# A change to a kernel

A Trainium2 kernel in raw Bass. Each change is traced through the code before it is run; then its result is given, and at the end why.

## The inputs

From the reference program:

~~~python
kernel_name = 'mk_recurrent_d4_jaxref_r8_984bf0'
~~~

The reference program's inputs, by name, type and shape:

~~~text
L0_attn_x: float32 [1, 2048, 128]
L0_attn_Wq: float32 [128, 128]
L0_attn_bq: float32 [128]
L0_attn_Wk: float32 [128, 128]
L0_attn_bk: float32 [128]
L0_attn_Wv: float32 [128, 128]
L0_attn_bv: float32 [128]
L0_attn_Wo: float32 [128, 128]
L0_attn_bo: float32 [128]
L0_ffn_weight: float32 [128, 128]
L0_ffn_aux_weight1: float32 [128, 128]
L0_ffn_aux_weight2: float32 [128, 128]
L0_ffn_bias: float32 [128]
L1_attn_Wq: float32 [128, 128]
L1_attn_bq: float32 [128]
L1_attn_Wk: float32 [128, 128]
L1_attn_bk: float32 [128]
L1_attn_Wv: float32 [128, 128]
L1_attn_bv: float32 [128]
L1_ffn_router_weight: float32 [32, 128]
L1_ffn_e_score_bias: float32 [32]
L1_ffn_gate_up_proj: float32 [32, 128, 128]
L1_ffn_down_proj: float32 [32, 128, 64]
L1_ffn_shared_gate_w: float32 [128, 128]
L1_ffn_shared_up_w: float32 [128, 128]
L1_ffn_shared_down_w: float32 [128, 128]
L2_attn_W_qkv: float32 [384, 128]
L2_attn_b_qkv: float32 [384]
L2_ffn_Wg: float32 [128, 24]
L2_ffn_W1: float32 [24, 128, 512]
L2_ffn_b1: float32 [24, 512]
L2_ffn_W2: float32 [24, 512, 128]
L2_ffn_b2: float32 [24, 128]
L2_ffn_ln_hid_w: float32 [4, 512]
L2_ffn_ln_hid_b: float32 [4, 512]
L2_ffn_ln_out_w: float32 [128]
L2_ffn_ln_out_b: float32 [128]
L3_attn_qw: float32 [128, 128]
L3_attn_kw: float32 [128, 128]
L3_attn_vw: float32 [128, 128]
L3_attn_ow: float32 [128, 128]
L3_ffn_Wr: float32 [128, 8]
L3_ffn_br: float32 [8]
L3_ffn_W1: float32 [8, 128, 512]
L3_ffn_b1: float32 [8, 512]
L3_ffn_W2: float32 [8, 512, 128]
L3_ffn_b2: float32 [8, 128]
~~~

## The kernel

This version passes the check below. Parts that the changes do not touch are left out, as marked.

~~~python
from contextlib import ExitStack
import concourse.bass as bass
import numpy as np
from concourse import mybir
F32, BF16, I32 = mybir.dt.float32, mybir.dt.bfloat16, mybir.dt.int32
ALU, ACT, AX = mybir.AluOpType, mybir.ActivationFunctionType, mybir.AxisListType
T = 2048
D = 128
P = 128
NT = T // P
BLK = 512
NB = T // BLK
TPB = BLK // P
HEADS = 16
HD = D // HEADS
PARTS = 3
PRODUCTS = (3, 3, 1)
STK = sum(PRODUCTS) * HD
HALF = 64
# ... lines 20 to 30 left out
        self.engine, self.sem, self.n = engine, sem, 0
# ... lines 32 to 35 left out
class Stage:
# ... lines 37 to 40 left out
    def __exit__(self, *said):
        done = self.ctx.__exit__(*said)
# ... lines 43 to 45 left out
    def sb(self, name, shape, dt=F32):
        return self.ctx.enter_context(self.nc.sbuf_tensor(f"{self.tag}_{name}", list(shape), dt))
    def ps(self, name, shape, dt=F32):
        return self.ctx.enter_context(self.nc.psum_tensor(f"{self.tag}_{name}", list(shape), dt))
    def sem(self, name):
        sem = self.nc.alloc_semaphore(f"{self.tag}_{name}")
        self.sems.append(sem)
        return sem
# ... lines 54 to 62 left out
def load_constants(nc, K, A):
    with Stage(nc, "load") as S:
# ... lines 65 to 70 left out
        def _(sp):
            for dst, src in first:
                sp.dma_start(dst, src).then_inc(loaded, 16)
            for dst, n in ((K.squares, "squares"), (K.narrow, "narrow")):
                sp.dma_start(dst[:], A[n]).then_inc(K.weights_loaded, 16)
# ... lines 76 to 78 left out
        def _(dve):
# ... lines 80 to 86 left out
            dve.tensor_copy(K.ident_low[:, :], K.ident[HALF:P, :]).then_inc(made, 1)
            dve.tensor_scalar(K.neg_below_low[:, :], masks[HALF:P, 1, :], NEG, None, ALU.mult).then_inc(made, 1)
class Norm:
    def __init__(self, K, S, layer, pT):
        self.K, self.layer, self.pT = K, layer, pT
        self.mv = S.sb("norm_mv", [P, NT, 2])
        self.var, self.rstd, self.tmp = (S.sb(f"norm_{n}", [P, NT]) for n in ("var", "rstd", "tmp"))
        self.order, self.normed, self.turned, self.kept = (
            S.sem(f"norm_{n}") for n in ("order", "normed", "turned", "kept"))
    def act(self, act):
        for c in range(NB):
            act.wait_ge(self.turned, c + 1)
            act.activation(self.K.xnT[:, c * BLK:(c + 1) * BLK], self.pT[:, c % 2, :], ACT.Copy).then_inc(self.kept, 1)
    def dve(self, dve):
        K, mv = self.K, self.mv
# ... lines 102 to 111 left out
        for t in range(NT):
            dve.tensor_scalar(K.xn[:, t, :], K.x[:, t, :], mv[:, t, 0:1], self.rstd[:, t:t + 1],
                              ALU.subtract, ALU.mult).then_inc(self.normed, 1)
    def pe_turn(self, pe, c):
        if c >= 2:
            pe.wait_ge(self.kept, c - 1)
# ... lines 118 to 121 left out
    def pe(self, pe, block):
        for c in range(NB + 1):
            if c < NB:
                self.pe_turn(pe, c)
            if c >= 1:
                pe.wait_ge(self.kept, c)
                block(c - 1)
class Top1Routing:
    def __init__(self, nc, K, S, logits_bank, places_bank):
        E, SH = L3_E, [P, NT, L3_E]
        self.K = K
# ... lines 133 to 139 left out
        self.routed, self.exp_ready, self.exped, self.order, self.picked, self.located, self.counted = (
            S.sem(f"route_{n}") for n in ("routed", "exp_ready", "exped", "order", "picked", "located", "counted"))
# ... lines 142 to 160 left out
    def dve_step(self, dve, i):
        K, E, SH = self.K, L3_E, [P, NT, L3_E]
# ... lines 163 to 182 left out
        if i == 2:
# ... lines 184 to 186 left out
            chain(dve.scalar_tensor_tensor(cand, hit, float(4 * E), iota, ALU.mult, ALU.add))
# ... lines 188 to 190 left out
        if i == 3:
            dve.wait_ge(self.located, 1)
            chain(dve.tensor_copy(self.count[:, :, :], self.counts))
            for e in range(E):
                last = dve.tensor_tensor_scan(self.through[:, :, e], self.count[:, :, e], self.none[:, :], 0.0,
                                              ALU.add, ALU.add)
            chain(last)
        if i == 4:
# ... lines 199 to 203 left out
            chain(dve.tensor_tensor_scan(self.end[:, :], self.tiles_of[:, :], self.none[:, 0:E], 0.0, ALU.add, ALU.add))
            chain(dve.tensor_tensor(self.start[:, :], self.end[:, :], self.tiles_of[:, :], ALU.subtract))
        if i == 5:
            chain(dve.tensor_tensor(base, self.through[:, :, :], self.count[:, :, :], ALU.subtract))
            chain(dve.scalar_tensor_tensor(base, self.start[:, :].unsqueeze(1).broadcast_to(SH), float(P), base,
                                           ALU.mult, ALU.add))
            dve.tensor_tensor(base, base, self.within, ALU.add).then_inc(self.counted, 1)
# ... lines 211 to 216 left out
            SB = [P, L3_TILES, E]
            chain(dve.tensor_tensor(self.behind[:, :, :], K.iota[:, 0:L3_TILES].unsqueeze(2).broadcast_to(SB),
                                    self.end[:, :].unsqueeze(1).broadcast_to(SB), ALU.is_ge))
            chain(dve.reduce_sum(self.expert[:, :], self.behind[:, :, :], AX.X))
            chain(dve.tensor_scalar(self.expert[:, :], self.expert[:, :], float(E - 1), None, ALU.min))
            dve.tensor_copy(K.tile_expert[:, :], self.expert[:, :])
# ... lines 223 to 229 stand in the diff
        pv = S.ps("pv", [P, 2, BLK])
        norm = Norm(K, S, layer, pv)
        swp = S.sb("swp", [P, 2, BLK]) if rope else None
# ... lines 233 to 240 stand in the diff
        ones_in = S.sem("ones_in")
# ... lines 242 to 254 stand in the diff
                sp.dma_start(dst, src).then_inc(sem, 16)
            if rope:
                sp.wait_ge(K.rope_loaded, 32)
            for dst, src, sem in loads:
                sp.dma_start(dst, src).then_inc(sem, 16)
            for w in range(2):
                for a, done in enumerate((hi, mid, lo)):
                    sp.wait_ge(done, NB * (w + 1))
# ... lines 263 to 278 stand in the diff
                w, b = divmod(n, NB)
                cols = slice(b * BLK, (b + 1) * BLK)
                if n == 0:
                    pe.wait_ge(K.weights_loaded, WEIGHT_LOADS)
                    if rope:
                        pe.wait_ge(scaled_q, 2)
                if n >= 4:
                    pe.wait_ge(whole, n - 3)
                mm = pe.matmul(pq[:, n % 4, :], w_qk[w], K.xnT[:, cols], start=True, stop=True)
                if rope:
                    if n >= 2:
                        pe.wait_ge(whole, n - 1)
                    mm = pe.matmul(ps_swap[:, n % 2, :], w_swapped[w], K.xnT[:, cols], start=True, stop=True)
                mm.then_inc(projected, 1)
                if rope and n == PLACES_AT:
                    routing.pe_places(pe)
            early = 2 if rope else NB
            norm.pe(pe, lambda b: project(b) if b < early else None)
            if rope:
                routing.pe_logits(pe)
            for n in range(early, N):
                project(n)
            if rope:
                pe.wait_ge(routing.counted, 1)
            for t in range(NT if rope else 0):
                if t % TPB == 0 and t >= 2 * TPB:
                    pe.wait_ge(vkept, t // TPB - 1)
                mm = pe.matmul(pv[:, t // TPB % 2, t % TPB * P:(t % TPB + 1) * P], K.xnT[:, t * P:(t + 1) * P],
                               wv, start=True, stop=True)
                if t % TPB == TPB - 1:
                    mm.then_inc(vproj, 1)
# ... lines 310 to 312 left out
        def _(act):
            if rope:
                act.wait_ge(K.weights_loaded, WEIGHT_LOADS)
                for i, w in enumerate((wq, rope[0])):
                    act.mul(scaled[:, i, :], w, scale).then_inc(scaled_q, 1)
            norm.act(act)
            if not rope:
                act.wait_ge(K.weights_loaded, WEIGHT_LOADS)
                act.mul(bias[:, :], bq, scale).then_inc(scaled_q, 1)
                act.wait_ge(scaled_q, 1)
            for n in range(N + 1):
                w, b = divmod(n, NB)
# ... lines 325 to 342 stand in the diff
                for c in range(NB):
# ... lines 344 to 355 stand in the diff
                w, b = divmod(n, NB)
                cols = slice(b * BLK, (b + 1) * BLK)
                dve.wait_ge(projected, n + 1)
                chain(dve.tensor_tensor(swp[:, n % 2, :], ps_swap[:, n % 2, :], rope[3][:, cols], ALU.mult))
                if n >= 4:
                    dve.wait_ge(hi, n - 3)
                chain(dve.tensor_tensor(full[:, n % 4, :], pq[:, n % 4, :], rope[2][:, cols], ALU.mult))
                dve.tensor_tensor(full[:, n % 4, :], full[:, n % 4, :], swp[:, n % 2, :], ALU.add).then_inc(whole, 1)
            if rope:
                turn(0)
            for n in range(N + 1):
                if rope and n + 1 < N:
                    turn(n + 1)
                if n < N:
                    w, b = divmod(n, NB)
# ... lines 371 to 384 stand in the diff
                            routing.dve_step(dve, i)
def query_loads(K, h):
    yield 0, 2 * PARTS * HD, K.parts[0][h].rearrange("a d t -> (a d) t").unsqueeze(0).broadcast_to([2, PARTS * HD, T])
    yield 2 * PARTS * HD, STK, K.parts[0][h, 0]
def key_loads(K, h):
    for part, n in enumerate(PRODUCTS):
        at = sum(PRODUCTS[:part]) * HD
        yield at, at + n * HD, K.parts[1][h, part].unsqueeze(0).broadcast_to([n, HD, T])
def first_queries(K, causal):
# ... lines 394 to 404 stand in the diff
    runs = []
    if causal:
        units = [[piece(u, b) for b in range(NB)] for u in range(4)]
        units += [[piece(u + 8, 3, True)] + [piece(u, b) for b in (1, 2, 3)] for u in range(4, 8)]
        units += [[piece(u, 3, True), piece(u, 2, True), piece(u + 1, 2), piece(u + 1, 3)] for u in (8, 10)]
    else:
        units = [[piece(u, b) for b in range(NB)] for u in range(NT)]
    for i in range(NT):
        hi = (i + 1) * P if causal else T
        blocks = [(b, min(BLK, hi - b * BLK)) for b in range(NB) if b * BLK < hi]
        each = 1 if causal else 2
        for k in range(0, len(blocks), each):
            runs.append((i, blocks[k:k + each], causal and k + each >= len(blocks)))
    return units, runs
def attention_heads(nc, K, layer, causal, scatter=None, spread=()):
    units, runs = causal_plan(causal)
    NU, ITEMS = len(units), len(runs)
    chunks = [(u, k) + piece for u, pieces in enumerate(units) for k, piece in enumerate(pieces)]
    NC = len(chunks)
    first_chunk = [NB * u for u in range(NU + 2)]
    ROUND = 3
    SLACK = 2
    LEAD = SLACK + (ITEMS * 2 // 5 if causal else ITEMS // 4)
    EVEN = 550
    FILLED, RING, SUMS = (3, 3, 2) if causal else (4, 3, 1)
    before = [sum(len(blocks) for _, blocks, _ in runs[:j]) for j in range(ITEMS + 1)]
    BLOCKS = before[-1]
    load = [EVEN + sum(c1 - c0 for _, _, c0, c1, _ in pieces) for pieces in units]
    upto = [round(ITEMS * sum(load[:u]) / sum(load)) for u in range(NU + 1)]
# ... lines 434 to 438 left out
    with Stage(nc, f"heads{layer}") as S:
        qs = [K.first_q] + [S.sb(f"qs{i}", [P, T], BF16) for i in range(1, ROUND)]
        ks = [K.first_k] + [S.sb(f"ks{i}", [P, T], BF16) for i in range(1, ROUND)]
# ... lines 442 to 446 left out
        left, warm = S.sb("left", [P, NT]), S.sb("warm", [P, 1])
        if causal:
# ... lines 449 to 454 left out
        preset, scored, exped, filled, taken, splitting, split, rows_in, v_in, used, ot_kept, zeroed = (
            S.sem(n) for n in ("preset", "scored", "exped", "filled", "taken", "splitting", "split", "rows_in", "v_in",
                               "used", "ot_kept", "zeroed"))
        v_preset, masked_set = S.sem("v_preset"), S.sem("masked_set")
        feed = None if causal else FirstFeedForward(K, S, pS, probs)
        divide = None if causal else Denominators(K, S, ot[(HEADS - 1) % ROUND][:, 0, :])
        ones_set = [None] + [S.sem(f"ones_set{i}") for i in range(1, ROUND)]
        stacked = [K.first_loaded[causal]] + [S.sem(f"stacked{i}") for i in range(1, ROUND)]
# ... lines 463 to 469 stand in the diff
            for h in range(HEADS):
                one_head(h // ROUND, h % ROUND)
        def exists(p, c):
            return not isinstance(p, int) or ROUND * p + c < HEADS
        def place(p, c, n):
            return n + (1 if n >= TURN_AT and exists(p, c + 1) else 0)
        def load_stacks(p, c):
            h = ROUND * p + c
            for half in (0, HALF):
                for row, end, src in query_loads(K, h):
                    yield qs[c % ROUND][half + row:half + end, :], src, stacked[c % ROUND]
                for row, end, src in key_loads(K, h):
                    yield ks[c % ROUND][half + row:half + end, :], src, stacked[c % ROUND]
        def split_max(queue, g):
            queue.wait_ge(splitting, 4 * g + 1)
            if g > 0:
                queue.wait_ge(rows_in, 16 * PARTS * g)
            queue.tensor_copy(max_parts[:, 0, :], neg_max[:, :]).then_inc(splitting, 1)
            queue.wait_ge(splitting, 4 * g + 2)
            queue.tensor_tensor(left[:, :], neg_max[:, :], max_parts[:, 0, :], ALU.subtract).then_inc(splitting, 1)
            queue.wait_ge(splitting, 4 * g + 3)
            queue.tensor_copy(max_parts[:, 1, :], left[:, :]).then_inc(splitting, 1)
            queue.wait_ge(splitting, 4 * g + 4)
            queue.tensor_tensor(max_parts[:, 2, :], left[:, :], max_parts[:, 1, :], ALU.subtract).then_inc(split, 1)
        def store_sums(queue, h, c, stored):
            for b in range(NB):
                queue.dma_start(K.head_out[h, :, b * BLK:(b + 1) * BLK], ot[c][b * 32:b * 32 + HD + 1, 0, :])\
                     .then_inc(stored, 16)
            for k, b in SECOND:
                queue.dma_start(K.head_more[h, :, (b - 2) * BLK:(b - 1) * BLK], ot[c][k * 32:k * 32 + HD + 1, 1, :])\
                     .then_inc(stored, 16)
        LAST = HEADS - 1
        def store_last(queue, turn):
            queue.wait_ge(ot_kept, LAST + 2)
            kept = ot[LAST % ROUND]
# ... lines 505 to 507 left out
            for dst, src in pieces[turn::2]:
                queue.dma_start(dst, src).then_inc(last_stored, 16)
        @block.sync
        def _(sp):
# ... lines 512 to 515 left out
            def one_head(p, c):
                if exists(p, c + 2):
                    for i, (dst, src, sem) in enumerate(load_stacks(p, c + 2)):
                        sp.wait_ge(scored, EVENTS * (ROUND * p + c) + 2 + 2 * i)
                        sp.dma_start(dst, src).then_inc(sem, 16)
# ... lines 521 to 525 left out
                for dst, src, sem in spread[ROUND * p + c:ROUND * p + c + 1]:
                    sp.dma_start(dst, src).then_inc(sem, 16)
            sp.wait_ge(ones_set[1], 1)
            for dst, src, sem in load_stacks(0, 1):
                sp.dma_start(dst, src).then_inc(sem, 16)
# ... lines 531 to 544 left out
        def _(pool):
            def take_v(p, c):
# ... lines 547 to 549 left out
                pool.tensor_copy(vh[c % ROUND][:, :, 0:HD], K.v[:, :, bass.ds(h * HD, HD)]).then_inc(v_in, 1)
            def one_head(p, c):
# ... lines 552 to 559 left out
                if not causal and exists(p, c + 1):
# ... lines 561 to 571 left out
            for i in range(1, ROUND):
                pool.memset(ks[i][HALF // 2:HALF, :], 1.0).then_inc(ones_set[i], 1)
                pool.wait_ge(ones_set[i], 1)
            for i in range(ROUND):
                pool.memset(vh[i][:, :, HD:VW], 0.0).then_inc(zeroed, 1)
            pool.wait_ge(zeroed, ROUND)
            for i in range(ROUND):
                pool.memset(vh[i][:, :, HD:HD + 1], 1.0).then_inc(v_preset, 1)
# ... lines 580 to 583 left out
            if not causal:
# ... lines 585 to 587 left out
        def _(pe):
            def bank_of(c, j, k):
                return (BLOCKS * c + before[j] + k) % FILLED
            def fill(p, c, j):
                n = BLOCKS * (ROUND * p + c) + before[j + 1]
                i, blocks, _ = runs[j]
# ... lines 594 to 599 stand in the diff
                    rows = slice(HALF, HALF + STK)
                    mm = pe.matmul(pM[:, bank_of(c, j, k), 0:w], qs[c % ROUND][rows, i * P:(i + 1) * P],
                                   ks[c % ROUND][rows, b * BLK:b * BLK + w], start=True, stop=True)
                mm.then_inc(filled, 1)
            def turn(p, c, event):
                e, slot = event
# ... lines 606 to 610 left out
            def score_chunk(p, c, n):
# ... lines 612 to 619 left out
                diag = causal and c0 == u * P
                rows, mask = slice(0, STK + PARTS), slice(0, HALF)
# ... lines 622 to 679 left out
        def _(act):
# ... lines 681 to 685 left out
            def keep_sums(h):
                act.wait_ge(used, NU * (h + 1) + 2)
                act.activation(ot[h % ROUND][:, 0, :], pO[:, 0, :], ACT.Copy).then_inc(ot_kept, 1)
# ... lines 689 to 712 left out
        def _(dve):
            def take(p, c, j):
# ... lines 715 to 717 left out
                at = [(BLOCKS * c + before[j] + k) % FILLED for k in range(len(blocks))]
                if not causal:
                    both = pM[:, at[0]:at[0] + 2, :]
                    dve.reduce_max(run_max[:, i, blocks[0][0] // 2:blocks[0][0] // 2 + 1], both.rearrange("p k c -> p (k c)"),
                                   AX.X).then_inc(taken, 2)
                else:
                    for (b, w), bank in zip(blocks, at):
                        if masked:
                            if BLOCKS * g + before[j] > TPB:
                                dve.wait_ge(taken, BLOCKS * g + before[j] - TPB + 1)
                            dve.tensor_tensor_reduce(masked_out[:, i % TPB, 0:w], pM[:, bank, 0:w], mask_end[:, BLK - w:BLK], 1.0,
                                                     LOWEST, ALU.add, ALU.max, run_max[:, i, b:b + 1]).then_inc(taken, 1)
                            continue
                        dve.reduce_max(run_max[:, i, b:b + 1], pM[:, bank, 0:w], AX.X).then_inc(taken, 1)
                if j < ITEMS - 1:
                    return
                dve.wait_ge(taken, BLOCKS * (g + 1))
# ... lines 735 to 769 left out
class FirstFeedForward:
    STEPS = 4 * NB
    def __init__(self, K, S, ring, probs):
        self.K, self.ring, self.probs = K, ring, probs
        self.ffn, self.ffn_kept, self.tanhed, self.gate_kept, self.bias_gated = (
            S.sem(n) for n in ("ffn", "ffn_kept", "tanhed", "gate_kept", "bias_gated"))
    def pe_step(self, pe, m):
        K, ring = self.K, self.ring.shape[1]
# ... lines 778 to 782 left out
        cols = slice(b * BLK, (b + 1) * BLK)
# ... lines 784 to 786 left out
        else:
            still, w, bias = ((self.probs[1], K.w["L0_ffn_aux_weight2"], K.row["L0_ffn_bias"]),
# ... lines 789 to 795 left out
    def act_all(self, act):
        K, ring = self.K, self.ring.shape[1]
        for m in range(self.STEPS):
            n, b = divmod(m, NB)
            cols = slice(b * BLK, (b + 1) * BLK)
            act.wait_ge(self.ffn, m + 1)
            if n < 2:
                act.activation(self.probs[n][:, cols], self.ring[:, m % ring, :], ACT.Copy).then_inc(self.ffn_kept, 1)
# ... lines 804 to 815 left out
    def pool_gate_bias(self, pool):
        K = self.K
# ... lines 818 to 821 left out
        pool.tensor_tensor(K.x[:, :, :], K.x[:, :, :], K.xn[:, :, :], ALU.add).then_inc(self.bias_gated, 1)
    def pe_done(self, pe):
        pe.wait_ge(self.ffn_kept, self.STEPS)
class Denominators:
    def __init__(self, K, S, last):
        self.K, self.last = K, last
# ... lines 828 to 832 left out
    def sp_others(self, sp):
        K, n, rows = self.K, self.others, slice(0, self.others * HD)
        sp.dma_start(self.packed[rows, :], K.head_out[0:n, HD, :].rearrange("h (c t) -> h c t", c=HD))\
          .then_inc(self.den_in, 16)
        sp.dma_start(K.sums0[rows, :], K.head_out[0:n, 0:HD, :]).then_inc(self.rows_in, 16)
# ... lines 838 to 841 left out
        sp.dma_start(K.inv0[rows, :], K.head_inv[0:n].unsqueeze(1).broadcast_to([n, HD, T])).then_inc(self.rows_in, 16)
    def sp_last(self, sp):
        K, rows = self.K, slice(self.others * HD, P)
# ... lines 845 to 849 left out
    def spread_inverse(self, queue, turn):
        K, rows = self.K, slice(self.others * HD, P)
        queue.wait_ge(self.last_inverted, 1)
# ... lines 853 to 863 left out
def finish_layer0(nc, K):
    with Stage(nc, "finish0") as S:
        sums, inv = K.sums0, K.inv0
        pR = S.ps("pR", [P, NB, BLK])
        scaled, rows, order = (S.sem(n) for n in ("scaled", "rows", "order"))
# ... lines 869 to 880 left out
        def _(dve):
            chain = Chain(dve, order)
            for c in range(NB):
                cols = slice(c * BLK, (c + 1) * BLK)
                dve.wait_ge(K.last_in[c], 32)
                dve.tensor_tensor(sums[:, cols], sums[:, cols], inv[:, cols], ALU.mult).then_inc(scaled, 1)
# ... lines 887 to 896 left out
class Top6Routing:
    def __init__(self, nc, K, A, S):
        E = L1_E
        self.K, self.A = K, A
# ... lines 901 to 906 left out
        (self.routed, self.exp_ready, self.exped, self.order, self.weighed, self.turned, self.comb_kept) = (
            S.sem(f"route_{n}") for n in (
                "routed", "exp_ready", "exped", "order", "weighed", "turned", "comb_kept"))
    def store(self, sp):
        for c in range(2):
            cols = slice(c * T // 2, (c + 1) * T // 2)
            sp.wait_ge(self.comb_kept, c + 1)
            sp.dma_start(self.K.comb1[:, cols], self.combT[:, cols]).then_inc(self.K.comb_stored, 16)
# ... lines 915 to 928 left out
    def dve_keep(self, dve, banks):
        for c in range(2):
            dve.wait_ge(self.turned, c + 1)
            cols = slice(c * T // 2, (c + 1) * T // 2)
            dve.tensor_copy(self.combT[:, cols], banks[0:L1_E, cols]).then_inc(self.comb_kept, 1)
    def dve_step(self, dve, i, bank):
        K, E = self.K, L1_E
        shape = [P, NT, E]
        gates, total, mask, hit = self.gates[:, :, :], self.total[:, :], self.mask[:, :, :], self.hit[:, :, :]
        if i == 0:
# ... lines 939 to 943 left out
            dve.tensor_tensor(self.shifted[:, :, :], logits, self.mx[:, :].unsqueeze(2).broadcast_to(shape),
                              ALU.subtract).then_inc(self.exp_ready, 1)
# ... lines 946 to 976 left out
def attention_row_sums(nc, K, A, layer, wq, wk, wv, bq, bk, bv, loads=()):
    scale = float(np.float32(1.0) / np.sqrt(np.float32(D)))
    with Stage(nc, f"rowsum{layer}") as S:
# ... lines 980 to 985 left out
        (projected, kept, vproj, vkept, scored, maxed, exped, order) = (
            S.sem(n) for n in ("projected", "kept", "vproj", "vkept", "scored", "maxed", "exped", "order"))
# ... lines 988 to 996 left out
        def _(pe):
# ... lines 998 to 1013 left out
            for i in range(NT):
# ... lines 1015 to 1018 left out
                hi = (i + 1) * P
# ... lines 1020 to 1031 left out
        def _(act):
            norm.act(act)
            for n in range(2 * NB):
                w, b = divmod(n, NB)
                act.wait_ge(projected, n + 1)
                act.activation((qT, kT)[w][:, b * BLK:(b + 1) * BLK], pS[w][:, b * BLK:(b + 1) * BLK], ACT.Identity,
                               bias=(bq, bk)[w][:, :]).then_inc(kept, 1)
            for i in range(NT):
                if i == 1:
                    routing.act_exp(act)
                hi = (i + 1) * P
# ... lines 1043 to 1080 left out
def ffn_top6(nc, K):
    with Stage(nc, "top6") as S:
# ... lines 1083 to 1087 left out
        order, opened, gated, mixed, downed, y_kept, y_turned, g_kept, mixing, summing = (S.sem(n) for n in (
# ... lines 1089 to 1215 left out
class Attention2:
    def __init__(self, K, S, banks):
        self.K = K
        self.w_qk, self.b_qk = (K.w["L2_Wq"], K.w["L2_Wk"]), (K.col["L2_bq"], K.col["L2_bk"])
        self.wv, self.bv = K.w["L2_Wv"], K.row["L2_bv"]
        self.scale = float(np.float32(1.0) / np.sqrt(np.float32(D)))
# ... lines 1222 to 1230 left out
            S.sem(n) for n in ("projected", "kept", "vproj", "vkept", "scored", "maxed", "exped", "turned",
                               "turn_kept", "summed", "inverted", "finished", "att_order"))
        self.groups = [i // TPB + 1 for i in ATT_ORDER]
        self.before = [sum(self.groups[:s]) for s in range(NT + 1)]
# ... lines 1235 to 1248 left out
    def act_project(self, act):
        for n in range(2 * NB):
            w, b = divmod(n, NB)
            act.wait_ge(self.projected, n + 1)
            act.activation((self.qT, self.kT)[w][:, b * BLK:(b + 1) * BLK], self.pS[:, b, :], ACT.Identity,
                           bias=self.b_qk[w]).then_inc(self.kept, 1)
# ... lines 1255 to 1261 left out
        K = self.K
# ... lines 1263 to 1314 left out
    def act_exp(self, act, s):
        i = ATT_ORDER[s]
        act.wait_ge(self.maxed, s + 1)
        act.activation(self.probs[s % 2][:, 0:(i + 1) * P], self.scores_row[:, 0:(i + 1) * P], ACT.Exp,
                       bias=self.neg[:, i:i + 1], scale=self.scale, accum_out=self.den[:, i:i + 1])\
# ... lines 1320 to 1341 left out
def layer2(nc, K, A):
    E, H, R, SH = L2_E, L2_H, L2_HALF, [P, NT, L2_E]
    GT = NT // L2_GROUPS
    HALF_TILES = NT // 2
    with Stage(nc, "second") as S:
# ... lines 1347 to 1351 left out
        def part(n):
            return work[:, n * NT * E:(n + 1) * NT * E].rearrange("p (t e) -> p t e", e=E)
        raw, shifted, gates, hit, cand, prod, base = (part(n) for n in range(7))
        chosen, kept = [part(7), part(8)], [part(9), part(10)]
# ... lines 1356 to 1371 left out
        bias, bias_more, sel = S.sb("bias", [R, H + D], BF16), S.sb("bias_more", [R, H + D], BF16), S.sb(
# ... lines 1373 to 1400 left out
        def few_at(j):
            at = j % 2 * L2_AT_ONCE
            return few[:, at:at + L2_AT_ONCE, :]
        X_AT = [0, 1, 2, 3, 4, 5, 6, 7, 4, 5, 6, 7]
        def x_rows_at(j):
            at, rows = X_AT[j], slice(X_AT[j] % 4 * L2_AT_ONCE, (X_AT[j] % 4 + 1) * L2_AT_ONCE)
# ... lines 1407 to 1471 left out
        def _(pe):
# ... lines 1473 to 1504 left out
            def open_tile(n):
                e = n % E
                j, at = divmod(n, L2_AT_ONCE)
# ... lines 1508 to 1520 left out
            for n in range(L2_TILES):
                open_tile(n)
                j, at = divmod(n, L2_AT_ONCE)
# ... lines 1524 to 1563 left out
        def _(act):
# ... lines 1565 to 1576 left out
            for n in range(L2_TILES):
# ... lines 1578 to 1581 left out
                j, at = divmod(n, L2_AT_ONCE)
# ... lines 1583 to 1596 left out
            def keep_y(n):
                j, at = divmod(n, L2_AT_ONCE)
# ... lines 1599 to 1623 left out
        def _(dve):
# ... lines 1625 to 1716 left out
            def combine_out(c):
# ... lines 1718 to 1734 left out
                for t in rows:
                    dve.scalar_tensor_tensor(K.g[:, t, :], y_got[0][:, t, :], rstd[:, t:t + 1], ln_out[:, 1, :],
                                             ALU.mult, ALU.add).then_inc(out_normed, 1)
# ... lines 1738 to 1767 left out
        def _(pool):
# ... lines 1769 to 1776 left out
            def gather(c):
                for t in range(TPB * c, TPB * (c + 1)):
                    if t >= TPB:
                        pool.wait_ge(taken, t - TPB + 1)
# ... lines 1781 to 1830 left out
class Top1Scatter:
    def __init__(self, nc, K):
        self.K, self.scattered = K, nc.alloc_semaphore("scattered3")
        self.listed = nc.alloc_semaphore("listed3")
    def tile(self, pool, t):
        K = self.K
# ... lines 1837 to 1853 left out
        K = self.K
# ... lines 1855 to 1858 left out
def experts_top1(nc, K, out):
    RING, rows, rows_in = L3_RING, K.rows3, K.rows3_in
    with Stage(nc, "experts3") as S:
# ... lines 1862 to 1868 left out
        turned, turn_kept, w1_kept, opened_a, opened_b, rectified_a, rectified_b, closed, kept = (
            S.sem(n) for n in ("turned", "turn_kept", "w1_kept", "opened_a", "opened_b", "rectified_a", "rectified_b",
                               "closed", "kept"))
        sums_in, den_in, inverted, inv_stored, inv_in, scaled, projected, s_kept, order = (
            S.sem(n) for n in ("sums_in", "den_in", "inverted", "inv_stored", "inv_in", "scaled", "projected", "s_kept",
# ... lines 1874 to 1881 left out
        LAST = L3_TILES - 1
        SCALE_AT = 12
# ... lines 1884 to 1898 left out
        def _(pool):
# ... lines 1900 to 1905 left out
            pool.dma_start(sums[:, :], K.head_out[:, 0:HD, :]).then_inc(sums_in, 16)
            pool.dma_start(sums_more[:, :], K.head_more[:, 0:HD, :]).then_inc(sums_in, 16)
            pool.wait_ge(inverted, 1)
            for half in range(2):
                pool.dma_start(K.head_inv[:, half * T // 2:(half + 1) * T // 2].rearrange("h (c t) -> h c t", c=HD // 2),
                               packed[half * P // 2:(half + 1) * P // 2, :]).then_inc(inv_stored, 16)
            pool.wait_ge(inv_stored, 32)
            pool.dma_start(den[:, :], K.head_inv.unsqueeze(1).broadcast_to([HEADS, HD, T])).then_inc(inv_in, 16)
            for k in range(L3_TILES):
                pool.wait_ge(kept, k + 1)
# ... lines 1916 to 1921 left out
        def _(pe):
# ... lines 1923 to 1927 left out
            def open_tile(k):
# ... lines 1929 to 1931 left out
                for f in range(L3_F):
                    bank, done, free = (pA, opened_a, rectified_a) if f < 2 else (pB, opened_b, rectified_b)
# ... lines 1934 to 1937 left out
                    if f % 2 == 1:
                        mm.then_inc(done, 1)
            def close_tile(k):
                e, n = expert(pe, k), k % 2
                if k >= 2:
                    pe.wait_ge(kept, k - 1)
# ... lines 1944 to 1963 left out
            for b in range(NB):
# ... lines 1965 to 1968 left out
                mm.then_inc(projected, 1)
        @block.scalar
        def _(act):
            def keep_turned(k):
# ... lines 1973 to 1975 left out
                act.activation(rowsT[:, k % 2, :], pT[:, k % 2, 0:P], ACT.Copy).then_inc(turn_kept, 1)
            def rectify(k):
# ... lines 1978 to 1981 left out
                for f in range(2):
                    last = act.activation(innerT[:, n, f * P:(f + 1) * P], pA[:, n, f * P:(f + 1) * P], ACT.Relu,
                                          bias=w1[:, n, L3_H + f:L3_H + f + 1])
# ... lines 1985 to 1994 left out
            for b in range(NB):
                act.wait_ge(projected, b + 1)
# ... lines 1997 to 2004 left out
        def _(dve):
# ... lines 2006 to 2024 left out
            def keep_result(k):
                e = expert(dve, k)
                dve.wait_ge(closed, k + 1)
                dve.tensor_tensor(outs[:, k, :], pY[:, k % 2, 0:D], K.b2_3[:, bass.ds(e, 1), :], ALU.add)\
                   .then_inc(kept, 1)
# ... lines 2030 to 2036 left out
            for k in range(L3_TILES):
# ... lines 2038 to 2043 left out
                if SCALE_AT <= k < SCALE_AT + NB:
                    cols = slice((k - SCALE_AT) * BLK, (k - SCALE_AT + 1) * BLK)
# ... lines 2046 to 2050 left out
                    dve.tensor_tensor(sums[:, cols], sums[:, cols], den[:, cols], ALU.mult).then_inc(scaled, 1)
            for c in range(NB):
# ... lines 2053 to 2056 left out
                dve.tensor_tensor(K.x[:, ts, :], K.x[:, ts, :], gate[:, ts, :], ALU.add).then_inc(summed, 1)
# ... lines 2058 to 2064 left out
def recurrent_layers(nc, A, out):
    with ExitStack() as ctx:
        def sb(name, shape, dt=F32):
            return ctx.enter_context(nc.sbuf_tensor(f"k_{name}", list(shape), dt))
        def dram(name, shape, dt=F32):
            return nc.dram_tensor(f"k_{name}_dram", tuple(shape), dt, kind="Internal").ap()
        K = Kept()
        K.x, K.xn, K.s, K.g, K.v = (sb(n, [P, NT, D]) for n in ("x", "xn", "s", "g", "v"))
        K.xnT = sb("xnT", [D, T])
        K.ident = sb("ident", [P, P])
        K.ident_b, K.above_b, K.ones_b, K.neg_above, K.neg_below = (
            sb(n, [P, P], BF16) for n in ("ident_b", "above_b", "ones_b", "neg_above", "neg_below"))
        K.ident_low, K.neg_below_low = (sb(n, [HALF, P], BF16) for n in ("ident_low", "neg_below_low"))
        K.squares = sb("squares", [D, len(SQUARES), D])
        K.w = {n: K.squares[:, i, :] for i, n in enumerate(SQUARES)}
        K.narrow = sb("narrow", [P, sum(NARROW.values())])
        K.col, at = {}, 0
# ... lines 2082 to 2084 left out
        K.iota, K.floor, K.after = K.col["c_iota"], K.col["c_floor"], K.col["c_after"]
        K.wr1, K.wg2, K.wr3 = K.col["wr1"], K.col["wg2"], K.col["wr3"]
        K.sgate1, K.sup1, K.sdown1 = K.w["sgate1"], K.w["sup1"], K.w["sdown1"]
        K.rows_of = sb("rows_of", [P, sum(ROWS.values())])
        K.row, at = {}, 0
# ... lines 2090 to 2092 left out
        K.stats = sb("stats", [P, NT, 6])
        K.coef = sb("coef", [P, 2, NT])
        K.slot_i, K.place_i = sb("slot_i", [P, 2, NT], I32), sb("place_i", [P, 2, NT], I32)
        K.parts = [dram(f"parts{w}", (HEADS, PARTS, HD, T), BF16) for w in range(2)]
        K.head_out = dram("head_out", (HEADS, HD + 1, T))
        slots_x, slots_hid = ([dram(f"{n}{k}", ((L2_SLOTS + T) * w,)) for k in range(2)]
                              for n, w in (("x_slots", D), ("hid_slots", L2_H)))
        K.x_slots, K.hid_slots = ([a.rearrange("(n d) -> n d", d=w) for a in slots]
                                  for slots, w in ((slots_x, D), (slots_hid, L2_H)))
        K.h_slots, K.y_slots = ([dram(f"{n}{k}", (L2_SLOTS, w)) for k in range(2)]
                                for n, w in (("h_slots", L2_H), ("y_slots", D)))
        slots_x3 = dram("x3_slots", (L3_TILES * P * D,))
        K.x3_slots, K.y_tokens = slots_x3.rearrange("(n d) -> n d", d=D), dram("y_tokens", (T + L3_TILES * P, D))
        K.token_of, K.token_ids = dram("token_of", (L3_TILES * P, 1), I32), sb("token_ids", [P, NT], I32)
        K.rows3_in = [nc.alloc_semaphore(f"rows3_in{n}") for n in range(L3_GROUPS)]
        K.slot_token = sb("slot_token", [P, L3_TILES], I32)
        K.head_more = dram("head_more", (HEADS, HD + 1, T // 2))
        K.head_inv = dram("head_inv", (HEADS, T))
        K.last_in = [nc.alloc_semaphore(f"last_in{b}") for b in range(NB)]
        K.sums0, K.inv0 = K.xnT, K.s[:, :, :].rearrange("p t d -> p (t d)")
        K.to_clear = [a[0:n * w].rearrange("(p c) -> p c", p=P) for a, n, w in (
            *((a, L2_SLOTS, D) for a in slots_x), *((a, L2_SLOTS, L2_H) for a in slots_hid),
            (slots_x3, L3_TILES * P, D))]
        K.slot3_i, K.gate = sb("slot3_i", [P, NT], I32), sb("gate", [P, NT])
        K.tile_expert = sb("tile_expert", [P, L3_TILES], I32)
        K.weights_loaded, K.l1_loaded, K.rope_loaded, K.l3_loaded, K.cleared = (
            nc.alloc_semaphore(n) for n in ("weights_loaded", "l1_loaded", "rope_loaded", "l3_loaded", "cleared"))
        K.clears = 16 * (2 + sum(-(-a.shape[1] // CLEAR) for a in K.to_clear))
        with ExitStack() as layer1:
            def sb1(name, shape, dt=F32):
                return layer1.enter_context(nc.sbuf_tensor(f"k_{name}", list(shape), dt))
            K.zeros = sb1("zeros", [P, CLEAR])
            K.comb1, K.comb_stored = dram("comb1", (L1_E, T)), nc.alloc_semaphore("comb_stored")
            K.row_den, K.row_zero, K.row_inv, K.row_weight = (
                sb1(n, [P, NT]) for n in ("row_den", "row_zero", "row_inv", "row_weight"))
# ... lines 2128 to 2134 stand in the diff
            clears = [(a[:, c:min(c + CLEAR, a.shape[1])], K.zeros[:, 0:min(CLEAR, a.shape[1] - c)], K.cleared)
                      for a in K.to_clear for c in range(0, a.shape[1], CLEAR)]
            clears += [(K.token_of, A["c_spare3"], K.cleared), (K.token_ids[:, :], A["c_ids"], K.cleared)]
            attention_heads(nc, K, 0, causal=False, spread=clears)
            first0.close()
            finish_layer0(nc, K)
            loads = [(dst[:], A[n], K.l1_loaded) for dst, n in ((K.gate1, "gate1"), (K.up1, "up1"), (K.down1, "down1"))]
# ... lines 2142 to 2145 left out
        K.w1_3, K.w2_3 = sb("w1_3", [D, L3_E, L3_H + L3_F]), sb("w2_3", [P, L3_E, L3_F, D])
        K.b2_3, K.rows3 = sb("b2_3", [P, L3_E, D]), sb("rows3", [P, L3_TILES, D])
        with ExitStack() as first3:
            K.first_q, K.first_k = (first3.enter_context(nc.sbuf_tensor(f"heads3_{n}_first", [P, T], BF16)) for n in "qk")
            with ExitStack() as rotary:
                K.cos, K.sin = (rotary.enter_context(nc.sbuf_tensor(f"k_{n}", [D, T], F32)) for n in ("cos", "sin"))
                head_projections(nc, K, 3, K.w["L3_attn_qw"], K.w["L3_attn_kw"], K.w["L3_attn_vw"],
                                 rope=(K.w["L3_qw_swapped"], K.w["L3_kw_swapped"], K.cos, K.sin),
                                 first=[(K.cos[:], A["c_cos"], K.rope_loaded), (K.sin[:], A["c_sin"], K.rope_loaded)],
                                 loads=[(dst[:], src, K.l3_loaded) for dst, src in (
                                     (K.w1_3, A["w1_3"]), (K.w2_3, A["w2_3"]),
                                     (K.b2_3, A["L3_ffn_b2"].partition_broadcast(P)))])
            attention_heads(nc, K, 3, causal=True, scatter=Top1Scatter(nc, K))
        experts_top1(nc, K, out)
def constants():
    i, tok = np.arange(P), np.arange(NT)[None, :] * P + np.arange(P)[:, None]
    masks = np.stack([i[None, :] > i[:, None], i[None, :] < i[:, None], np.ones((P, P), bool)], axis=1)
# ... lines 2163 to 2168 left out
    freq = np.arange(T, dtype=f32)[None, :] * (f32(1) / f32(10000) ** (np.arange(0, HD, 2, dtype=f32) / f32(HD)))[:, None]
# ... lines 2170 to 2219 left out
~~~

## The check

Each version is built for the chip and then run in the instruction-level simulator with its race detector on. The run must end, and the outputs must be finite and agree with the reference within bounds. A version can fail by a data race, a semaphore race, a deadlock, NaN or inf, wrong values, a read of memory that it has not written, or a refusal by the build. The simulator fills memory that was never written with NaN and refuses most reads of bytes that still belong to an earlier tile. The race detector takes semaphore waits and drains, with what follows from them, as order. Queue order serves between TensorE's matmuls and transposes, except in the row-tile case below; on another engine it does not order a compute instruction's write after an earlier compute instruction's read, whatever the distance. It also counts as data races, when nothing orders them, two engines on one PSUM bank and 32-partition quadrant, reads included; two matmuls from different row tiles of one tiling mode into one bank and quadrant; and two Pool instructions in which different Q7 cores both read or both write the same 16 partitions, the cores being counted from each operand's start partition. A wait on an engine's compute instruction covers its earlier compute instructions. Most reads of SBUF or PSUM bytes last written under another tensor's name are refused, padding included.

## Change 1, to the kernel above

~~~diff
--- before.py
+++ after.py
@@ -223,7 +223,7 @@
 def head_projections(nc, K, layer, wq, wk, wv=None, bq=None, bk=None, rope=None, first=(), loads=()):
     with Stage(nc, f"proj{layer}") as S:
         scale = float(np.float32(HD) ** np.float32(-0.5))
-        full = S.sb("full", [P, 4, BLK])
+        full = S.sb("full", [P, 4, BLK]) if rope else None
         rest = S.sb("rest", [P, 4, BLK])
         parts = [[S.sb(f"part{w}{a}", [P, T], BF16) for a in range(PARTS)] for w in range(2)]
         pq = S.ps("pq", [P, 4, BLK])
@@ -233,8 +233,8 @@
         ps_swap = S.ps("ps_swap", [P, 2, BLK]) if rope else None
         scaled = S.sb("scaled", [P, 2, D]) if rope else None
         bias = None if rope else S.sb("bias", [P, 1])
-        (projected, vproj, taken, vkept, scaled_q, order, whole, hi, r1, mid, lo) = (
-            S.sem(n) for n in ("projected", "vproj", "taken", "vkept", "scaled_q", "order", "whole", "hi", "r1", "mid",
+        (projected, vproj, vkept, scaled_q, order, whole, hi, r1, mid, lo) = (
+            S.sem(n) for n in ("projected", "vproj", "vkept", "scaled_q", "order", "whole", "hi", "r1", "mid",
                                "lo"))
         stored = [S.sem(f"stored_{n}") for n in "qk"]
         routing = Top1Routing(nc, K, S, pv[:, 0, :], pv[:, 1, :]) if rope else None
@@ -242,13 +242,16 @@
         ROUTE_AT, PLACES_AT = (0, 1, 2, 5, 6, 6, 7, 8), 5
         block = S.block()
         N = 2 * NB
-        whole = whole if rope else taken
+        whole = whole if rope else r1
         w_qk = (scaled[:, 0, :] if rope else wq, wk)
         w_swapped = (scaled[:, 1, :], rope[1]) if rope else None
-        def load_first_queries(queue):
+        def load_first_queries(queue, landed):
             queue.wait_ge(stored[0], 16 * PARTS)
             for dst, src in first_queries(K, bool(rope)):
-                queue.dma_start(dst, src).then_inc(K.first_loaded[bool(rope)], 16)
+                queue.dma_start(dst, src).then_inc(landed[bool(rope)], 16)
+        def load_first_keys(queue, landed, part, half):
+            for dst, src in first_keys(K, parts[1][part], part, half):
+                queue.dma_start(dst, src).then_inc(landed[bool(rope)], 16)
         @block.sync
         def _(sp):
             for dst, src, sem in first:
@@ -263,16 +266,19 @@
                     if w == 1:
                         if a == 0:
                             sp.wait_ge(ones_in, 1)
-                        for dst, src in first_keys(K, parts[1][a], a):
-                            sp.dma_start(dst, src).then_inc(K.first_loaded[bool(rope)], 16)
-                    sp.dma_start(K.parts[w][:, a, :, :], parts[w][a][:, :]).then_inc(stored[w], 16)
-                    if rope and (w, a) == (1, 0):
-                        load_first_queries(sp)
+                        load_first_keys(sp, K.first_loaded, a, 0)
+                    if w == 0 or rope:
+                        sp.dma_start(K.parts[w][:, a, :, :], parts[w][a][:, :]).then_inc(stored[w], 16)
             for w in range(2):
                 sp.wait_ge(stored[w], 16 * PARTS)
         @block.gpsimd
         def _(pool):
             pool.memset(K.first_k[HALF // 2:HALF, :], 1.0).then_inc(ones_in, 1)
+            for a, done in enumerate((hi, mid, lo)):
+                pool.wait_ge(done, 2 * NB)
+                load_first_keys(pool, K.first_by_pool, a, HALF)
+                if rope and a == 0:
+                    load_first_queries(pool, K.first_by_pool)
         @block.tensor
         def _(pe):
             def project(n):
@@ -325,18 +331,19 @@
                 cols = slice(b * BLK, (b + 1) * BLK)
                 if n < N and not rope:
                     act.wait_ge(projected, n + 1)
-                    if n >= 4:
-                        act.wait_ge(r1, n - 3)
-                    act.activation(full[:, n % 4, :], pq[:, n % 4, :], ACT.Identity, bias=(bias[:, :], bk)[w],
-                                   scale=scale if w == 0 else 1.0).then_inc(taken, 1)
-                if n < N:
+                    act.activation(parts[w][0][:, cols], pq[:, n % 4, :], ACT.Identity, bias=(bias[:, :], bk)[w],
+                                   scale=(scale, 1.0)[w]).then_inc(hi, 1)
+                elif n < N:
                     act.wait_ge(whole, n + 1)
                     act.activation(parts[w][0][:, cols], full[:, n % 4, :], ACT.Copy).then_inc(hi, 1)
                 if n >= 1:
                     w, b = divmod(n - 1, NB)
                     act.wait_ge(r1, n)
-                    act.activation(parts[w][1][:, b * BLK:(b + 1) * BLK], rest[:, (n - 1) % 4, :], ACT.Copy)\
-                       .then_inc(mid, 1)
+                    part, left = parts[w][1][:, b * BLK:(b + 1) * BLK], rest[:, (n - 1) % 4, :]
+                    if rope:
+                        act.activation(part, left, ACT.Copy).then_inc(mid, 1)
+                    else:
+                        act.activation(part, left, ACT.Identity, bias=(bias[:, :], bk)[w]).then_inc(mid, 1)
                 if rope and n == ROUTE_AT[1]:
                     routing.act_exp(act)
             if rope:
@@ -344,12 +351,17 @@
                     act.wait_ge(vproj, c + 1)
                     act.activation(*v_block(c), ACT.Copy).then_inc(vkept, 1)
             else:
-                load_first_queries(act)
+                for a, done in enumerate((hi, mid, lo)):
+                    act.wait_ge(done, 2 * NB)
+                    act.dma_start(K.parts[1][:, a, :, :], parts[1][a][:, :]).then_inc(stored[1], 16)
+                load_first_queries(act, K.first_loaded)
         @block.vector
         def _(dve):
             chain = Chain(dve, order)
             norm.dve(dve)
             dve.wait_ge(K.weights_loaded, WEIGHT_LOADS)
+            if not rope:
+                dve.wait_ge(scaled_q, 1)
             if rope:
                 dve.wait_ge(K.rope_loaded, 32)
             def turn(n):
@@ -371,14 +383,22 @@
                     dve.wait_ge(hi, n + 1)
                     if n >= 4:
                         dve.wait_ge(lo, n - 3)
-                    dve.tensor_tensor(rest[:, n % 4, :], full[:, n % 4, :], parts[w][0][:, b * BLK:(b + 1) * BLK],
-                                      ALU.subtract).then_inc(r1, 1)
+                    part = parts[w][0][:, b * BLK:(b + 1) * BLK]
+                    if rope:
+                        dve.tensor_tensor(rest[:, n % 4, :], full[:, n % 4, :], part, ALU.subtract).then_inc(r1, 1)
+                    else:
+                        dve.scalar_tensor_tensor(rest[:, n % 4, :], pq[:, n % 4, :], (scale, 1.0)[w], part, ALU.mult,
+                                                 ALU.subtract).then_inc(r1, 1)
                 if n >= 1:
                     w, b = divmod(n - 1, NB)
                     cols = slice(b * BLK, (b + 1) * BLK)
                     dve.wait_ge(mid, n)
-                    dve.tensor_tensor(parts[w][2][:, cols], rest[:, (n - 1) % 4, :], parts[w][1][:, cols],
-                                      ALU.subtract).then_inc(lo, 1)
+                    if rope:
+                        dve.tensor_tensor(parts[w][2][:, cols], rest[:, (n - 1) % 4, :], parts[w][1][:, cols],
+                                          ALU.subtract).then_inc(lo, 1)
+                    else:
+                        dve.scalar_tensor_tensor(parts[w][2][:, cols], rest[:, (n - 1) % 4, :], (bias[:, :], bk)[w],
+                                                 parts[w][1][:, cols], ALU.add, ALU.subtract).then_inc(lo, 1)
                 if rope:
                     for i, at in enumerate(ROUTE_AT):
                         if at == n:
@@ -394,11 +414,10 @@
     for half in (0, HALF):
         for row, end, src in query_loads(K, 0):
             yield K.first_q[half + row:half + end, :], src
-def first_keys(K, kept, part):
+def first_keys(K, kept, part, half):
     n, at = PRODUCTS[part], sum(PRODUCTS[:part]) * HD
-    for half in (0, HALF):
-        for k in range(n):
-            yield K.first_k[half + at + k * HD:half + at + (k + 1) * HD, :], kept[0:HD, :]
+    for k in range(n):
+        yield K.first_k[half + at + k * HD:half + at + (k + 1) * HD, :], kept[0:HD, :]
 def causal_plan(causal):
     def piece(u, b, second=False):
         return u, b, max(b * BLK, u * P if causal else 0), (b + 1) * BLK, second
@@ -463,7 +482,8 @@
         ot_stored = [S.sem(f"ot_stored{i}") for i in range(ROUND)]
         last_stored = S.sem("last_stored")
         block = S.block()
-        LOADS, FIRST_LOADS = 10, 4 + 2 * sum(PRODUCTS)
+        LOADS, FIRST_KEYS, FIRST_QUERIES = 10, sum(PRODUCTS), 4
+        FIRST_LOADS = FIRST_KEYS + (0 if causal else FIRST_QUERIES)
         SECOND = sorted({(k, b) for _, k, _, b, _, _, second in chunks if second})
         STORES = NB + len(SECOND)
         def every_head(one_head):
@@ -594,6 +614,8 @@
                 if j == 0:
                     loads = LOADS * (p + c // ROUND + 1) + (FIRST_LOADS - LOADS if c % ROUND == 0 else 0)
                     pe.wait_ge(stacked[c % ROUND], 16 * loads)
+                    if (p, c) == (0, 0):
+                        pe.wait_ge(K.first_by_pool[causal], 16 * (FIRST_KEYS + (FIRST_QUERIES if causal else 0)))
                 if not isinstance(n, int) or n > FILLED:
                     pe.wait_ge(taken, n - FILLED)
                 for k, (b, w) in enumerate(blocks):
@@ -2128,7 +2150,8 @@
             K.gate1, K.up1, K.down1 = sb1("gate1", [D, L1_E * L1_I]), sb1("up1", [D, L1_E * L1_I]), sb1(
                 "down1", [P, L1_J, D])
             first0 = layer1.enter_context(ExitStack())
-            K.first_loaded = [nc.alloc_semaphore(f"first_loaded{i}") for i in range(2)]
+            K.first_loaded, K.first_by_pool = ([nc.alloc_semaphore(f"{n}{i}") for i in range(2)]
+                                               for n in ("first_loaded", "first_by_pool"))
             K.first_q, K.first_k = (first0.enter_context(nc.sbuf_tensor(f"heads0_{n}_first", [P, T], BF16)) for n in "qk")
             load_constants(nc, K, A)
             head_projections(nc, K, 0, K.w["L0_attn_Wq"], K.w["L0_attn_Wk"], bq=K.col["L0_attn_bq"], bk=K.col["L0_attn_bk"])
~~~

### Trace

1. The hunks in order.
- `full` is allocated only for rope.
- Semaphore `taken` is dropped; without rope `whole` becomes `r1`.
- `load_first_queries` takes a semaphore pair `landed`; `load_first_keys` is new and loads one half.
- SP loads keys for half 0 only, stores `K.parts[1]` only with rope, and no longer loads queries.
- Pool gains DMAs: keys for half `HALF`, and with rope the queries, all on `K.first_by_pool`.
- ACT without rope writes `parts[w][0]` straight from `pq`, adds the bias into `mid`, stores `K.parts[1]`, then loads queries.
- DVE without rope waits `scaled_q` and uses `scalar_tensor_tensor` on `pq`, `rest` and the bias.
- `first_keys` takes `half`.
- `FIRST_LOADS` is recomputed; PE's `fill` waits on `first_by_pool` when `(p, c) == (0, 0)`.
- `K.first_by_pool` is allocated, two semaphores.

2. PSUM `pq` without rope. `pq` is [128, 4, 512] fp32, one bank per slot. The PE writes slot n%4, ACT reads it after `projected >= n+1` and increments `hi`, DVE reads it after `hi >= n+1` and increments `r1`. Can ACT and DVE meet on one bank? ACT's read of slot n is complete at `hi >= n+1`, and ACT next reads that bank at n+4, after `projected >= n+5`. The PE writes n+4 after `pe.wait_ge(whole, n - 3)`, now on `r1`: n=4 waits `r1 >= 1`, n=7 waits `r1 >= 4`. DVE's read is then done, and ACT's earlier read follows through `hi`. All three engines are ordered per bank.

3. Deadlock in that loop? PE n=4 needs `r1 >= 1`, which needs `hi >= 1`, which needs `projected >= 1`. ACT runs `norm.act` first, needing `turned` up to 4; `norm.pe` issues `project(0..3)` between turns, none with the `whole` wait since n < 4. ACT at n waits `r1 >= n`; DVE gives it in its iteration n-1, before waiting `mid >= n-1`, which ACT gave in iteration n-1. At n=8 ACT waits `r1 >= 8`, DVE waits `mid >= 8`; both are reached. No cycle forms.

4. `rest` reuse. DVE writes slot n%4 after `lo >= n-3`; `lo` for n-4 follows `mid >= n-3`, so ACT's read of that slot is covered. The removed `act.wait_ge(r1, n - 3)` guarded only `full`, unused now without rope. DVE's `lo` instruction reads `rest` written by DVE itself; `mid >= n` follows ACT's wait `r1 >= n`, which orders it.

5. Values. With s the scale and b the bias: hi = bf16(s·pq + b), rest = s·pq − hi, mid = bf16(rest + b), lo = (rest + b) − mid. Then hi + mid + lo = s·pq + b up to fp32 rounding, as before. For w=0 `bias` is `bq·scale`, for w=1 it is `bk` with scale 1.0. The second activation omits `scale`, taken as 1. DVE reads `bias` after `scaled_q >= 1` and `bk` after `weights_loaded`; both are written first.

6. Operand legality. The first `scalar_tensor_tensor` has one PSUM tensor input, an immediate and an SBUF bf16 input; the Trainium skill page "PSUM — Partial Sum Buffer" allows one PSUM tensor input per VectorE instruction. The second has `rest`, the pointer scalar and `parts[w][1]`. `rest`, `bias` and `parts` start at partition 0; `bk` is a `K.col` entry cut in left-out lines 2082 to 2084. Pool's DMAs are bf16 to bf16 and touch no PSUM. SBUF use shrinks.

7. Counts on `first_loaded`. `sum(PRODUCTS)` = 7; `first_queries` yields 2 × 2 = 4. Old total 4 + 14 = 18.
- Layer 0: SP 7 keys + ACT 4 queries = 11 = `FIRST_LOADS`; Pool 7 keys, PE waits 16·7 = 112.
- Layer 3: SP 7 = `FIRST_LOADS`; Pool 7 + 4 = 11, PE waits 176.
At (0,0) `loads` = 10 + (11 − 10) = 11, or 10 + (7 − 10) = 7. At (1,0) it is 21 or 17, the first loads plus one `load_stacks` of 10. Each wait is the full count of all DMAs then issued on that semaphore: the reload of slot 0 for head 3 is issued only after `scored` reaches head 1's events.

8. Does the new PE wait execute? `p` and `c` are plain Python integers in the `fill` of head 0, so `(p, c) == (0, 0)` holds there at j=0. `fill` reads rows 64..119 of `qs[0]` and `ks[0]`. Pool writes key rows 64..87 (part 0), 88..111 (part 1), 112..119 (part 2), exactly those. `score_chunk` reads rows 0..58; its waits lie in left-out lines 612 to 679 and are not judged. In layer 3 query rows 0..55 now arrive on `first_by_pool`; scores of a head need the maxima that come through `fill`, `taken` and `split_max`, so they follow the PE's wait.

9. Pool's DMAs against their neighbours. The memset covers `K.first_k` rows 32..63; Pool's key DMAs write rows 64..119, disjoint. SP writes rows 0..55 after `ones_in >= 1`, which orders its overlap at 32..55. Pool reads `parts[1][a][0:8]` after `done >= 8`, the last increment for w=1. Pool waits `stored[0] >= 48` before reading `K.parts[0]`; SP issues those three stores in w=0 without depending on Pool, so the wait is met.

10. `stored[1]` without rope. ACT waits on its own `hi` and `mid` at 8 and on `lo` at 8, then issues three DMAs of 16. SP waits `stored[1] >= 48`, the full total, with no other contributor since `w == 0 or rope` is false for w=1. `stored[0]` has three stores from SP, awaited at 48 by SP and ACT. Each semaphore stays on one DGE kind: `first_loaded` on SP and ACT, `first_by_pool` on Pool alone.

11. DMAs in flight at stage end. Pool's key DMAs read `parts[1]`, a buffer of the `proj` stage, and no `wait_ge` inside the stage names their semaphore. The next stage may reuse those bytes. In the old code SP's key loads also had no wait of their own: the Trainium skill page "DMA: Bandwidth & Descriptors" states that completion is not FIFO per issuing engine, though a semaphore write lands after that SDMA engine's earlier writes across queues. The old key loads preceded `stored[1]` stores on one queue; the new Pool loads have no such later awaited DMA. What orders them against the next stage is `Stage.__exit__`, of which lines 43 to 45 are left out. Writers in `heads` (`qs[1]`, `ks[1]`, the memsets, `ot`) have no printed wait on `first_by_pool`, and which of them write reused bytes is not worked out here. Without rope SP's key loads lose their following store as well. A race here is possible, not shown.

12. Semaphores: one is dropped per projection stage and two global ones are added; the total cannot be formed, and the growth is small.

13. Weighing. Counts, PSUM ordering, values and printed operands all close. The riskiest new access with a printed guard is the PE's read of rows 64..119 of `ks[0]`, closed by `pe.wait_ge(K.first_by_pool[causal], ...)`. The open point is step 11, a write-after-read on `parts[1]` across the stage boundary, which rests on unseen lines; a data race is the likeliest failure if one comes. The forecast is a pass.

Verdict before the run: it passes the check (chance of passing: 66 in 100).

### Result

The version failed with a data race.

~~~text
RaceCondition: Single-core race (core 0)
WRITE(heads0_probs0) without proper synchronization with prior op READ(proj0_part12) that updates first_loaded0 to 128, but this WRITE only waited on first_loaded0 >= 0. The prior op is SDMA packets on HWDGE queue of SP (qSPDynamicHW) engines 0,1,2,3,4,5,6,7 (#15 on engine 0).
Prior Instruction I-115 :  SP DMACopy wait:S[proj0_lo]>=8 out=[dt.bfloat16@heads0_k_first_set+98304:[[2048, 8], [1, 2048]]] in=[dt.bfloat16@proj0_part12_set:[[2048, 8], [1, 2048]]] queue=qSPDynamicHW mode=Copy oob_is_err=True cce_op=AluOpType.bypass single_packet=False ant_dge_precooked=False  update:S[first_loaded0]+=16
Current Instruction I-6131 : ACT Activation wait:S[heads0_ffn]>=1 out=[dt.float32@heads0_probs0_set:[[2048, 128], [1, 512]]] in=[dt.float32@heads0_pS_set:[[1536, 128], [1, 512]], 0, 1, 0] func=ActivationFunctionType.Copy  update:S[heads0_ffn_kept]++1
~~~

## Trying a fix

Step 11 names it: SP's last layer 0 key load, I-115, reads `proj0_part12` and raises `first_loaded0` to 128, while ACT's I-6131 write to `heads0_probs0` waited on 0. The patch has both queues await their full counts inside the stage.

~~~diff
--- before.py
+++ after.py
@@ -272,4 +272,5 @@
             for w in range(2):
                 sp.wait_ge(stored[w], 16 * PARTS)
+            sp.wait_ge(K.first_loaded[bool(rope)], 16 * (sum(PRODUCTS) + (0 if rope else 4)))
         @block.gpsimd
         def _(pool):
@@ -280,4 +281,5 @@
                 if rope and a == 0:
                     load_first_queries(pool, K.first_by_pool)
+            pool.wait_ge(K.first_by_pool[bool(rope)], 16 * (sum(PRODUCTS) + (4 if rope else 0)))
         @block.tensor
         def _(pe):
~~~

SP waits for 176 in layer 0 and 112 in layer 3, Pool for 112 and 176: every increment those semaphores receive inside the stage. ACT's queries need only SP's earlier stores, so no cycle forms. The existing `stored` waits likely reach the next stage through the same exit. The remaining risk is that left-out exit code or a fault in layer 3, which the failed run may not have reached. No memory is added. A pass is likely. Chance of passing: 86 in 100.

The patched version passed the check.

The pass confirms that awaiting both full counts before the stage ends cures the fault in the simulator; the patched version was not run on a chip. Neither wait was tested alone. The full counts also await query loads, which read no SBUF buffer of the stage, and in layer 3 SP's key loads already have awaited stores behind them. In layer 0 the patch gives up the overlap of the tails of SP's key loads and ACT's query loads with the next stage. The split over the queues stays.

## Why change 1 failed

The Trainium skill page "DMA: Bandwidth & Descriptors" gives the rule: within one queue of one DMA engine, a later completion shows that an earlier descriptor has finished reading; otherwise the ordering it names for a kernel author is the completion semaphore.

Before the change, the awaited store of `parts[1][a]` likely covered SP's load. The line `if w == 0 or rope` removed it in layer 0. On a chip, a late DMA read would put overwritten bytes into head 0's keys (not run).

The trace in hindsight. Step 11 reached the place and left the ordering to `Stage.__exit__`; step 13 then rested its forecast of a pass on that unseen exit, and the run refuted it.

The printed code pointed the other way. The projection stage ends SP's program with an explicit `sp.wait_ge(stored[w], 16 * PARTS)`, a sign that stage exit does not await SP's DMAs. In layer 0 the diff removed the only awaited DMA behind SP's reads of `parts[1]`, and the wait printed for `first_loaded` is the PE's, in `fill` of the next stage. A removed order with no printed replacement should have ranked as a data race.

Step 11 gave most weight to Pool's loads; the message names SP's. The patched version waits for both. The counts of steps 7 to 10 recount correctly.

To carry over. When a DMA that reads a stage's SBUF buffer, or the awaited DMA behind it, moves to another queue, find the wait that orders each remaining read before the first write to the reused bytes. A wait by one consumer in the next stage does not order other engines' writes to the reused bytes, unless those writes follow from that wait.
